# A change to a kernel

A Trainium2 kernel in raw Bass. Each change is traced through the code before it is run; then its result is given, and at the end why.

## The inputs

From the reference program:

~~~python
kernel_name = 'mk_decoder_postln_d2_seqx_r4_9d2732'
~~~

The reference program's inputs, by name, type and shape:

~~~text
x: float32 [4, 512, 256]
ctx_512: float32 [4, 1601, 128]
L0_attn_in_proj_weight: float32 [768, 256]
L0_attn_in_proj_bias: float32 [768]
L0_attn_out_proj_weight: float32 [256, 256]
L0_attn_out_proj_bias: float32 [256]
L0_xattn_Wq: float32 [256, 256]
L0_xattn_bq: float32 [256]
L0_xattn_Wk: float32 [128, 256]
L0_xattn_bk: float32 [256]
L0_xattn_Wv: float32 [128, 256]
L0_xattn_bv: float32 [256]
L0_ffn_w_router: float32 [16, 256]
L0_ffn_gate_up_proj: float32 [16, 256, 1024]
L0_ffn_down_proj: float32 [16, 512, 256]
L0_ffn_w_gate: float32 [512, 256]
L0_ffn_w_up: float32 [512, 256]
L0_ffn_w_down: float32 [256, 512]
L1_attn_wq_w: float32 [256, 256]
L1_attn_wq_b: float32 [256]
L1_attn_wk_w: float32 [256, 256]
L1_attn_wk_b: float32 [256]
L1_attn_wv_w: float32 [256, 256]
L1_attn_wv_b: float32 [256]
L1_attn_wo_w: float32 [256, 256]
L1_attn_wo_b: float32 [256]
L1_xattn_Wq: float32 [256, 256]
L1_xattn_bq: float32 [256]
L1_xattn_Wk: float32 [128, 256]
L1_xattn_bk: float32 [256]
L1_xattn_Wv: float32 [128, 256]
L1_xattn_bv: float32 [256]
L1_xattn_Wo: float32 [256, 256]
L1_xattn_bo: float32 [256]
L1_ffn_Wq: float32 [256, 256]
L1_ffn_routers: float32 [255, 256]
L1_ffn_leaf_keys: float32 [256, 256]
L1_ffn_leaf_values: float32 [256, 256]
L1_ffn_Wout_w: float32 [256, 256]
L1_ffn_Wout_b: float32 [256]
~~~

## The kernel

This version passes the check below. Parts that the changes do not touch are left out, as marked.

~~~python
from contextlib import ExitStack
import numpy as np
import concourse.bass as bass
from concourse import mybir
F32 = mybir.dt.float32
BF16 = mybir.dt.bfloat16
I32 = mybir.dt.int32
ALU = mybir.AluOpType
ACT = mybir.ActivationFunctionType
AX = mybir.AxisListType.X
P = 128
B, L, D = 4, 512, 256
# ... lines 13 to 15 left out
KD = D // P
# ... lines 17 to 21 left out
BANK = 512
# ... lines 23 to 25 left out
GROUPS = B * H // G
# ... lines 27 to 38 left out
CHUNKS = T // 2
# ... lines 40 to 44 left out
class Tail:
    def __init__(self, env, c, name, banks, tiles, kc, behind=0, inputs=True, copied=False, slots=None, scaled=False):
        self.env, self.tiles, self.kc, self.banks, self.behind = env, tiles, kc, banks, behind
# ... lines 48 to 51 left out
        sb, sem = env.alloc(c)
# ... lines 53 to 64 left out
        self.s_xb = sem(name + "_xb")
# ... lines 66 to 69 left out
        self.s_rstd = sem(name + "_rstd")
# ... lines 71 to 75 left out
        at = self.banks[which] * BANK + c % self.slots[which] * width
        return self.env.PS[:, at:at + width]
    def free(self, engine, sem, c, ring=None):
# ... lines 79 to 81 left out
    def pool_residual(self, pool, c, add):
        x = self.env.x
        for t in self.tiles(c):
            last = pool.tensor_tensor(x[:, t, :], x[:, t, :], add(t), ALU.add)
        last.then_inc(self.s_xb, 1)
# ... lines 87 to 122 left out
    def dve_add(self, dve, c):
        dve.wait_ge(self.s_pr, c + 1)
        dve.wait_ge(self.s_xb, c + 1)
        r = self.r[:, c % self.ring, :, :]
        dve.tensor_tensor(r, r, self.x_chunk(c), ALU.add).then_inc(self.s_r, 1)
    def dve_sum(self, dve, c, biased=True):
        dve.wait_ge(self.s_proj, c + 1)
        if biased:
            dve.wait_ge(self.s_xb, c + 1)
        self.free(dve, self.s_xn, c)
        dve.tensor_tensor(self.r[:, c % self.ring, :, :], self.ps(1, c).rearrange("p (t n) -> p t n", t=self.tc),
                          self.x_chunk(c), ALU.add).then_inc(self.s_r, 1)
    def dve_stats(self, dve, c, ready=None):
# ... lines 136 to 144 left out
        dve.tensor_scalar(self.ve[:, u, :], self.mv[:, u, :, 1], EPS, None, ALU.add).then_inc(self.s_ve, 1)
    def pool_rstd(self, pool, c):
        u = c % self.ring
        pool.wait_ge(self.s_ve, c + 1)
        pool.tensor_tensor(self.rstd[:, u, :], self.ve[:, u, :], self.env.mhalf[:, 0:self.tc], ALU.pow).then_inc(self.s_rstd, 1)
    def dve_apply(self, dve, c):
        u = c % self.ring
        dve.wait_ge(self.s_rstd, c + 1)
# ... lines 153 to 156 left out
    def dve_offset(self, dve, c):
        u = c % self.ring
        dve.wait_ge(self.s_rstd, c + 1)
# ... lines 160 to 196 left out
class Split:
    def __init__(self, env, c, name, width, bias, dst, slots, ring, rope=None, width_of=None):
        self.env, self.width, self.bias, self.dst, self.rope, self.ring = env, width, bias, dst, rope, ring
# ... lines 200 to 202 left out
        sb, sem = env.alloc(c)
# ... lines 204 to 233 left out
    def dve_rot(self, dve, n, full, ps_a, ps_b):
# ... lines 235 to 239 left out
        dve.scalar_tensor_tensor(self.ta[:, u, :], ps_a, ba, self.rope(n)[0], ALU.add, ALU.mult)
        dve.scalar_tensor_tensor(self.tb[:, u, :], ps_b, bb, self.rope(n)[1], ALU.add, ALU.mult).then_inc(self.s_rot, 1)
    def dve_rest(self, dve, n, ps=None):
# ... lines 243 to 249 left out
        else:
            dve.scalar_tensor_tensor(self.rest[:, u, 0:self.width_of(n)], ps, self.bias(n), self.parts[:, u, 0, 0:self.width_of(n)],
                                     ALU.add, ALU.subtract).then_inc(self.s_rest, 1)
    def pool_whole(self, pool, n):
# ... lines 254 to 257 left out
        pool.tensor_tensor(self.whole[:, u, :], self.ta[:, n % 2, :], self.tb[:, n % 2, :], ALU.add).then_inc(self.s_whole, 1)
# ... lines 259 to 263 left out
    def sp_out(self, sp, n):
        sp.wait_ge(self.s_lo, n + 1)
        for dst, parts in zip(self.dst(n), self.slots(n)):
            for s0, slots, j, same in slot_runs(parts):
                src = self.parts[:, n % self.ring, j:j + (1 if same else slots), 0:self.width_of(n)]
                if same:
                    src = src.to_broadcast([P, slots, self.width_of(n)])
# ... lines 271 to 275 left out
class WholeKeys:
    KH = -(-CTX // 2)
    PIECES = 2 * B * KD
    def __init__(self, env, c):
        self.env = env
        sb, sem = env.alloc(c)
# ... lines 282 to 307 left out
class KeyParts:
    def __init__(self, env, c):
        self.env = env
        sb, sem = env.alloc(c)
# ... lines 312 to 355 left out
class Values:
    def __init__(self, env, c, name, items, dst):
        self.env, self.items, self.dst = env, items, dst
        sb, sem = env.alloc(c)
# ... lines 360 to 394 left out
def l0_attn(nc, env):
    w, PS = env.w, env.PS
# ... lines 397 to 405 left out
    with ExitStack() as c_:
        sb, sem = env.alloc(c_)
        tail = Tail(env, c_, "t0", (2, 0, 2), tiles, KD, copied=True)
        keys = WholeKeys(env, c_)
        val = Values(env, c_, "xv", vitems, env.vx)
# ... lines 411 to 448 left out
        with nc.Block() as block:
# ... lines 450 to 628 left out
            def _(pool):
# ... lines 630 to 634 left out
                for i in range(0, ETILES, ZR):
                    n = min(ZR, ETILES - i)
                    pool.dma_start(env.xg[i * P:(i + n) * P, :].rearrange("(a p) n -> p a n", p=P),
                                   zt[:, :].unsqueeze(1).to_broadcast([P, n, D])).then_inc(s_zd, 16)
                pool.wait_ge(s_wa, 16 * (len(env.loads["a"]) - 2))
                for c in range(TB):
                    tail.pool_residual(pool, c, lambda t: w["a0_bout"])
# ... lines 642 to 645 left out
            def _(dve):
# ... lines 647 to 651 left out
                def attend(c):
                    v5 = qkv[:, c % 2, :, :].rearrange("p s (h n) -> p s h n", n=3 * HD)
                    dve.wait_ge(s_qkv, B * (c + 1))
                    for s in range(B):
                        pr = prod[:, s % 2, :, :].rearrange("p t (h d) -> p t h d", d=HD)
                        link(dve.tensor_tensor(pr, v5[:, s, :, 0:HD].unsqueeze(1).to_broadcast([P, B, H, HD]),
                                               v5[:, :, :, HD:2 * HD], ALU.mult))
                        last = dve.tensor_reduce(sc[:, s, :, :].rearrange("p t h -> p (t h)"),
                                                 prod[:, s % 2, :, :].rearrange("p t (h d) -> p (t h) d", d=HD), AX, ALU.add)
                    link(last)
                    link(dve.tensor_reduce(mx[:, :, :], sc[:, :, :, :].rearrange("p s t h -> p s h t"), AX, ALU.max))
                    dve.tensor_tensor(sc[:, :, :, :], sc[:, :, :, :],
                                      mx[:, :, :].unsqueeze(2).to_broadcast([P, B, B, H]),
# ... lines 665 to 669 left out
                    link(dve.tensor_reduce(sm[:, :, :], ex[:, :, :, :].rearrange("p s t h -> p s h t"), AX, ALU.add))
                    link(dve.reciprocal(rs[:, :, :], sm[:, :, :]))
                    link(dve.tensor_tensor(ex[:, :, :, :], ex[:, :, :, :],
                                           rs[:, :, :].unsqueeze(2).to_broadcast([P, B, B, H]), ALU.mult))
                    if c >= 2:
                        dve.wait_ge(tail.s_cT_ps, c - 1)
                    for s in range(B):
                        pr = prod[:, s % 2, :, :].rearrange("p t (h d) -> p t h d", d=HD)
                        m = dve.tensor_tensor(pr, ex[:, s, :, :].unsqueeze(3).to_broadcast([P, B, H, HD]),
# ... lines 679 to 684 left out
                        link(dve.tensor_tensor(half[:, :, :], prod[:, s % 2, 0:2, :], prod[:, s % 2, 2:4, :], ALU.add))
                        last = dve.tensor_tensor(cx[:, c % 2, s, :], half[:, 0, :], half[:, 1, :], ALU.add)
# ... lines 687 to 696 left out
                link(dve.scalar_tensor_tensor(brow[:, 0, :], bpart[:, 1, :], env.ident[0:3, 1:2], brow[:, 0, :], ALU.mult, ALU.add))
                dve.scalar_tensor_tensor(bparts[:, :], brow[:, 1, :], env.ident[0:3, 2:3], brow[:, 0, :],
                                         ALU.mult, ALU.add).then_inc(s_bp, 1)
# ... lines 700 to 702 left out
                dve.tensor_copy(bkb[:, :, :], w["c0_bk"].unsqueeze(2).to_broadcast([P, KD, P])).then_inc(s_bkb, 1)
# ... lines 704 to 707 left out
def l0_xattn(nc, env):
    w, PS = env.w, env.PS
# ... lines 710 to 713 left out
    env.logits = M_PS[:, P:P + T * E]
    with ExitStack() as c_:
        sb, sem = env.alloc(c_)
        ctx_sb = sb("ctx_sb", [P, B, CT, CD], F32)
        kp = KeyParts(env, c_)
# ... lines 719 to 753 left out
        s_xb = sem("c0_xb")
# ... lines 755 to 757 left out
        s_rstd = sem("c0_rstd")
# ... lines 759 to 761 left out
        env.s_fw = sem("f_w")
# ... lines 763 to 765 left out
        with nc.Block() as block:
# ... lines 767 to 909 left out
            def _(pool):
                pool.wait_ge(s_cq, 1)
                for t in range(T):
                    last = pool.tensor_tensor(env.x[:, t, :], env.x[:, t, :], w["c0_bv"], ALU.add)
                last.then_inc(s_xb, 1)
                for t in range(T):
# ... lines 916 to 918 left out
                    pool.tensor_tensor(rstd[:, :], ve[:, :], env.mhalf[:, 0:1], ALU.pow).then_inc(s_rstd, 1)
            @block.vector
            def _(dve):
# ... lines 922 to 932 left out
                def shift(t):
# ... lines 934 to 936 left out
                    link(dve.tensor_tensor(top[:, t:t + 1], mxs[:, t:t + 1], cq[:, t:t + 1], ALU.add))
                    dve.tensor_tensor(nb[:, t:t + 1], cq[:, t:t + 1], top[:, t:t + 1], ALU.subtract).then_inc(s_nb, 1)
                def norm(t):
                    dve.wait_ge(s_pr, t + 1)
                    link(dve.reciprocal(rinv[:, t:t + 1], rsum[:, t:t + 1]))
                    if t == 0:
                        dve.wait_ge(s_xb, 1)
                    dve.wait_ge(s_ops, t + 1)
                    dve.scalar_tensor_tensor(r[:, t % 2, :], O_PS[:, 0:D], rinv[:, t:t + 1], env.x[:, t, :],
                                             ALU.mult, ALU.add).then_inc(s_r, 1)
# ... lines 947 to 949 left out
                    dve.tensor_scalar(ve[:, :], mv[:, 1:2], EPS, None, ALU.add).then_inc(s_ve, 1)
                    dve.wait_ge(s_rstd, t + 1)
                    dve.tensor_scalar(env.x[:, t, :], r[:, t % 2, :], mv[:, 0:1], rstd[:, 0:1],
                                      ALU.subtract, ALU.mult).then_inc(s_xn, 1)
                for t in range(T):
                    last = dve.tensor_tensor_reduce(byc[:, t, :], env.x[:, t, :], crow[:, 0:D], 1.0, 0.0,
                                                    ALU.mult, ALU.add, cx[:, t:t + 1])
                link(last)
                dve.tensor_scalar(cq[:, :], cx[:, :], crow[:, D:D + 1], None, ALU.add).then_inc(s_cq, 1)
# ... lines 959 to 968 left out
def l0_ffn(nc, env, hb):
    w, PS = env.w, env.PS
    R = 3
    with ExitStack() as c_:
        sb, sem = env.alloc(c_)
# ... lines 974 to 1027 left out
        with ExitStack() as c2:
            sb2, sem2 = env.alloc(c2)
# ... lines 1030 to 1067 left out
            with nc.Block() as block:
# ... lines 1069 to 1192 left out
                def _(dve):
# ... lines 1194 to 1198 left out
                    te = lambda a: a.unsqueeze(2).to_broadcast([P, T, E])
                    ie = iota.unsqueeze(1).to_broadcast([P, T, E])
# ... lines 1201 to 1204 left out
                    link(dve.scalar_tensor_tensor(lg[:, :, :], lt[:, :, :], float(E), ie, ALU.mult, ALU.add))
# ... lines 1206 to 1208 left out
                    for t in range(T):
                        ins = dve.tensor_tensor(pre[:, t + 1, :], pre[:, t, :], oh[:, t, :], ALU.add)
# ... lines 1211 to 1215 left out
                    link(dve.tensor_scalar(e1[:, :], en[:, :], 1.0, None, ALU.add))
# ... lines 1217 to 1219 left out
                    link(dve.tensor_tensor(nt3[:, :, :], PS[:, BANK + E:BANK + 2 * E].unsqueeze(2).to_broadcast([P, E, E]),
                                           thr.unsqueeze(1).to_broadcast([P, E, E]), ALU.is_gt))
                    link(dve.tensor_reduce(nt[:, :], nt3[:, :, :], AX, ALU.add))
                    link(dve.tensor_copy(cs[:, 0, E:2 * E], nt[:, :]))
                    for n in range(4):
                        a, b, d = n % 2, (n + 1) % 2, 1 << n
                        link(dve.tensor_tensor(cs[:, b, E:2 * E], cs[:, a, E:2 * E], cs[:, a, E - d:2 * E - d], ALU.add))
                    end = cs[:, 0, E:2 * E]
                    link(dve.tensor_tensor(le[:, :, :], end[0:1, :].unsqueeze(1).to_broadcast([1, ETILES, E]),
                                           iota32[0:1, :].unsqueeze(2).to_broadcast([1, ETILES, E]), ALU.is_le))
                    link(dve.tensor_reduce(tf[:, :], le[:, :, :], AX, ALU.add))
# ... lines 1231 to 1234 left out
                    link(dve.scalar_tensor_tensor(sbase[:, :], st[:, :], float(P), PS[:, BANK:BANK + E], ALU.mult, ALU.add))
                    link(dve.tensor_tensor(lt[:, :, :], pre[:, 0:T, :], sbase[:, :].unsqueeze(1).to_broadcast([P, T, E]), ALU.add))
                    link(dve.tensor_tensor(lg[:, :, :], lt[:, :, :], oh[:, :, :], ALU.mult))
                    link(dve.tensor_reduce(sf[:, :], lg[:, :, :], AX, ALU.add))
                    dve.tensor_copy(slot[:, :], sf[:, :]).then_inc(s_slot, 1)
                    for n in range(2, ROUTE_ITEMS):
                        for t in range((n - 2) * TB, min((n - 1) * TB, T)):
                            dve.tensor_scalar(xs[:, t, :], env.x[:, t, :], sg[:, t:t + 1], None, ALU.mult).then_inc(s_xs, 1)
                        shared_dve(dve, n)
                    def hidden(j, u):
                        dve.wait_ge(s_g, j + 1)
                        if j >= R:
                            dve.wait_ge(s_yps, j - R + 1)
                        dve.tensor_tensor(ht[:, u, :, :].rearrange("p f n -> p (f n)"), sgt[:, j % 2, :],
                                          GU(j)[:, F:2 * F], ALU.mult).then_inc(s_h, 1)
                    def out(j, u):
                        dve.wait_ge(s_yps, j + 1)
                        if j >= R:
                            dve.wait_ge(s_yo[u], 16 * (j // R))
                        dve.tensor_copy(yt[:, u, :], Y_PS[:, 0:D]).then_inc(s_y, 1)
                    hidden(0, 0)
                    for j in range(1, ETILES):
                        hidden(j, j % R)
                        out(j - 1, (j - 1) % R)
                        if j in after_tile:
                            shared_dve(dve, after_tile[j])
                    out(LAST, LAST % R)
        env.next_layer()
        return combine_and_prepare(nc, env, hT, xs, slot, hb)
def combine_and_prepare(nc, env, hT, xs, slot, hb):
    w, PS = env.w, env.PS
    LAG, AHEAD = 4, 3
    LOADS = (6, 8, 10)
    LATE = 12
    blocks = [(b, name, m) for b in range(B) for name in ("q", "k") for m in range(KD)]
    REST = range(len(blocks) - KD, len(blocks))
# ... lines 1271 to 1280 stand in the diff
            return w["s_b" + name][:, m:m + 1], w["s_b" + name][:, 1 - m:2 - m]
        def dst(n):
            b, name, m = blocks[n]
            rows = (env.qs if name == "q" else env.ks).rearrange("(b h s m d) l -> b m s h d l", b=B, h=H, s=len(SLOTS[name]), m=KD)
            return [rows[b][m][s] for s in range(len(SLOTS[name]))]
        val = Values(env, c_, "sv", [(b, tuple(range(TB)), P) for b in range(B)], env.vs)
        sp_ = Split(env, c_, "sqk", L, bias, dst, lambda n: [(part,) for part in SLOTS[blocks[n][1]]], 4,
                    rope=lambda n: (env.cos, env.sin_neg if blocks[n][2] == 0 else env.sin))
        pair = lambda item: PS[:, (4 + 2 * (item % 2)) * BANK:(6 + 2 * (item % 2)) * BANK]
        item_of = lambda n: 3 * (n // 4) + n % 4 // KD
        def item_free(pe, item):
            b, what = divmod(item - 2, 3)
            if b >= 0:
                pe.wait_ge(val.s_v, b + 1) if what == 2 else sp_.freed(pe, 4 * b + KD * what + 1)
        def store(sp, n):
            if n % 4 == 3:
                val.sp_out(sp, n // 4)
            sp_.sp_out(sp, n)
        with nc.Block() as block:
            @block.gpsimd
            def _(pool):
                def gather(c):
                    for t in PAIR_TILES(c):
                        pool.indirect_dma_start(out=xs[:, t, :], out_offset=None, in_=env.yg,
                                                in_offset=bass.IndirectOffsetOnAxis(ap=slot[:, t:t + 1], axis=0)
                                                ).then_inc(s_ga[c], 16)
                for c in range(AHEAD):
                    gather(c)
                for c in range(STEPS):
                    if c < CHUNKS:
                        tail.pool_rstd(pool, c)
                    if c + AHEAD < CHUNKS:
                        gather(c + AHEAD)
                    if c == LAG - 2:
                        val.pool_init(pool)
                    for n in blocks_at(c):
                        sp_.pool_whole(pool, n)
                    for n in blocks_at(c - 1):
                        if n not in REST:
                            sp_.pool_lo(pool, n)
# ... lines 1321 to 1326 stand in the diff
                    if 2 <= c < CHUNKS + 2:
                        tail.pe_out(pe, c - 2)
                    for n in blocks_at(c):
                        b, name, m = blocks[n]
                        if m == 0:
                            pe.wait_ge(tail.s_xT, TB // 2 * (b + 1))
                            item_free(pe, item_of(n))
                        for k in range(KD):
                            last = pe.matmul(pair(item_of(n))[:, m * L:(m + 1) * L], w["s_w" + name][:, k, m * P:(m + 1) * P],
                                             env.xT[:, k, b * L:(b + 1) * L], start=(k == 0), stop=(k == KD - 1))
                        last.then_inc(sp_.s_full, 1)
                        if n % 4 == 3:
                            item_free(pe, 3 * b + 2)
                            for j in range(TB):
                                t = b * TB + j
                                for k in range(KD):
                                    last = pe.matmul(pair(3 * b + 2)[:, j * D:(j + 1) * D], env.xT[:, k, t * P:(t + 1) * P],
                                                     w["s_wv"][:, k, :], start=(k == 0), stop=(k == KD - 1))
                            last.then_inc(val.s_full, 1)
            @block.scalar
            def _(act):
                for c in range(STEPS):
                    if 2 <= c < CHUNKS + 2:
                        tail.act_out(act, c - 2)
                    if len(blocks_at(c - 1)) and blocks_at(c - 1)[-1] % 4 == 3:
                        b = blocks_at(c - 1)[-1] // 4
                        val.act_copy(act, b, pair(3 * b + 2))
                    for n in blocks_at(c - 1):
                        if n not in REST:
                            sp_.act_mid(act, n)
                    for n in blocks_at(c):
                        if n not in REST:
# ... lines 1359 to 1365 stand in the diff
                        dve.wait_ge(tail.s_r, c + 1)
                        dve.wait_ge(s_ga[c], 16 * 2)
                        dve.tensor_tensor(tail.r[:, u, :, :], tail.r[:, u, :, :], xs[:, 2 * c:2 * c + 2, :],
                                          ALU.add).then_inc(s_all, 1)
                        tail.dve_stats(dve, c, ready=s_all)
                    if 1 <= c <= CHUNKS:
                        tail.dve_apply(dve, c - 1)
                    for n in blocks_at(c):
                        m = blocks[n][2]
                        ps = pair(item_of(n))
                        sp_.dve_rot(dve, n, n - m + KD, ps[:, m * L:(m + 1) * L], ps[:, (1 - m) * L:(2 - m) * L])
                    for n in blocks_at(c - 1):
                        if n not in REST:
                            sp_.dve_rest(dve, n)
            @block.sync
            def _(sp):
                def load(g):
                    hb.load_q(sp, g, g)
                    hb.load_k(sp, g, g)
                for n in range(LATE):
                    if n == LOADS[0]:
                        sp_.sp_end(sp, 4)
                    if n in LOADS:
                        load(LOADS.index(n))
                    store(sp, n)
    return LaterKeys(sp_, val, store, range(LATE, len(blocks)), REST)
class LaterKeys:
    def __init__(self, split, val, store, late, rest):
        self.split, self.val, self.store, self.late, self.rest = split, val, store, late, rest
    def landed(self, engine, b):
        engine.wait_ge(self.val.s_out[b % 2], 16 * TB * (b // 2 + 1))
    def stored(self, engine):
        self.split.sp_end(engine, self.rest[-1] + 1)
        self.val.sp_end(engine)
class HeadBuffers:
    RING = 3
    def __init__(self, env, c, name, NK, causal, qp, kp, vp, Q=None):
# ... lines 1403 to 1405 left out
        sb, _ = env.alloc(c)
        self.K = sb(name + "_K", [P, self.RING, G * NK], BF16)
        self.Q = Q if Q is not None else sb(name + "_Q", [P, self.RING, G, L], BF16)
    def grow(self, env, c, name, ring):
        sb, sem = env.alloc(c)
# ... lines 1411 to 1446 left out
        self.env, self.tail, self.split = env, tail, split
# ... lines 1448 to 1450 left out
        env, (b, m) = self.env, divmod(n, KD)
# ... lines 1452 to 1472 left out
def heads_loop(nc, env, name, hb, OT, keys=None, queries=None):
    PS = env.PS
# ... lines 1475 to 1512 left out
    with ExitStack() as c:
        sb, sem = env.alloc(c)
# ... lines 1515 to 1543 left out
        with nc.Block() as block:
# ... lines 1545 to 1582 left out
            def _(pool):
# ... lines 1584 to 1591 left out
                def reload_v(g, u):
                    pool.wait_ge(s_pv, g * KT + (PR + KT))
                    load_v(g + R, u)
                def triangle(g, kt):
                    pool.wait_ge(s_exp, g * PAIRS + (kt + 1) * (G // 2))
                    square = Pr[:, kt, :, 0:P]
                    pool.affine_select(square, square, [[0, G], [1, P]], ALU.is_ge, 0.0, base=0,
                                       channel_multiplier=-1).then_inc(s_tri, 1)
                if not causal:
                    for n in LATER:
                        queries.split.pool_lo(pool, n)
                    queries.stored(pool)
                for g in range(R):
                    load_v(g, g)
                def parts(g):
                    pool.wait_ge(s_cuts, g + 1)
                    if g:
                        pool.wait_ge(s_1, shift_at(g - 1) + 1)
                    pool.tensor_copy(mh[:, :, 0, :], by(g)).then_inc(s_step, 1)
                    pool.wait_ge(s_step, g + 1)
                    pool.tensor_tensor(mh[:, :, 1, :], by(g), mh[:, :, 0, :], ALU.subtract).then_inc(s_mh, 1)
                if not causal:
                    for g in range(GROUPS):
                        if 2 <= g <= GROUPS - R + 1:
                            reload_v(g - 2, (g - 2) % R)
                        parts(g)
                    return
                for n in keys.rest:
                    keys.split.pool_lo(pool, n)
                pool.wait_ge(keys.split.s_lo, keys.rest[-1] + 1)
                for u in range(hb.RING, R):
                    hb.ones(pool, u).then_inc(s_ones, 1)
                pool.wait_ge(s_ones, R - hb.RING)
                for g in range(GROUPS):
                    for kt in range(KT):
# ... lines 1627 to 1632 stand in the diff
                    if place >= R1 and place - R1 in by_scalar:
                        pe.wait_ge(s_mrow, by_scalar[place - R1] + 1)
                    elif place >= R1:
                        pe.wait_ge(s_1free, reduced(place - R1))
                def unit(g, u, n, first):
                    if n == 0:
                        pe.wait_ge(hb.s_kq[u], 16 * hb.LOADS * (first + 1))
                    bank_free(at(g, n))
                    h, qt, e = units[n]
                    tile, to, out = base(h), place(h, 0), bank(at(g, n))
                    if qt is None:
                        for t in range(TB):
                            last = pe.matmul(out[:, t * LEFT:(t + 1) * LEFT],
                                             hb.q(u)[tile:tile + HALF, to, t * P:(t + 1) * P],
                                             hb.k(u)[tile:tile + HALF, to, cut[e]:NK], start=True, stop=True,
                                             tile_position=(tile, 0))
                    else:
                        width = (qt + 1) * P if causal else cut[e + 1] - cut[e]
                        last = pe.matmul(out[:, 0:width], hb.q(u)[tile:tile + HALF, to, qt * P:(qt + 1) * P],
                                         hb.k(u)[tile:tile + HALF, to, cut[e]:cut[e] + width], start=True, stop=True,
                                         tile_position=(tile, 0))
                    last.then_inc(s_1, 1)
                def shift(g):
                    bank_free(shift_at(g))
                    pe.wait_ge(s_mh, g + 1)
                    pe.matmul(M_PS(g), mh[:, :, :, :].rearrange("p o e c -> p (o e c)"), env.identb,
                              start=True, stop=True).then_inc(s_1, 1)
                def scores(g, u, kt, h, first):
                    p = (kt * G + h) // 2
                    if p == 0:
                        pe.wait_ge(s_mq[u], 32 * (first + 1))
                    if g or p >= 2:
                        pe.wait_ge(s_exp, g * PAIRS + (p - 1))
                    r = rows(kt)
                    w_ = L - q0(kt)
# ... lines 1668 to 1727 left out
            def _(act):
                def output(g):
                    act.wait_ge(s_pv, g * KT + (PR + KT))
                    act.activation(OT[:, g:g + 1, :].rearrange("p g n -> p (g n)"), O_PS, ACT.Copy).then_inc(s_ot, 1)
# ... lines 1732 to 1769 left out
            def _(dve):
                def unit(g, n):
# ... lines 1772 to 1778 left out
                    elif causal:
                        k1 = (qt + 1) * P
                        dve.tensor_tensor_reduce(src[:, 0:k1], src[:, 0:k1], env.later[:, L - k1:L], 1.0, -3e38,
                                                 ALU.add, ALU.max, mx[:, g % 2, col + qt:col + qt + 1]).then_inc(s_1free, 1)
                    else:
                        dve.tensor_reduce(part[:, g % 2, col + qt, e:e + 1], src[:, 0:cut[e + 1] - cut[e]], AX, ALU.max).then_inc(s_1free, 1)
                def of_cuts(g):
                    dve.wait_ge(s_1free, reduced(at(g, U - 1)))
                    if g >= 2:
                        dve.wait_ge(s_mh, g - 1)
                    dve.tensor_reduce(mx[:, g % 2, :], part[:, g % 2, :, :], AX, ALU.max, negate=True).then_inc(s_cuts, 1)
                def high(g):
                    dve.wait_ge(s_1free, reduced(at(g, U - 1)))
                    dve.tensor_scalar(mh[:, :, 0, :], by(g), -1.0, None, ALU.mult).then_inc(s_step, 1)
                def low(g):
                    dve.wait_ge(s_step, g + 1)
                    dve.scalar_tensor_tensor(mh[:, :, 1, :], by(g), -1.0, mh[:, :, 0, :], ALU.mult, ALU.subtract).then_inc(s_mh, 1)
                def shift(g):
                    dve.wait_ge(s_1, shift_at(g) + 1)
                    dve.tensor_copy(mrow[:, :], M_PS(g)).then_inc(s_1free, 1)
                for g in range(GROUPS):
                    for n in range(U):
                        unit(g, n)
                        if causal and (g, n) in rest_after:
                            keys.split.dve_rest(dve, rest_after[g, n])
                        if not causal and not g and n in split_after:
                            queries.split.dve_rest(dve, split_after[n], queries.ps(split_after[n]))
                        if g and n == 0 and not causal:
                            of_cuts(g - 1)
                        if causal and g and n == BEHIND - 3:
                            high(g - 1)
                        if causal and g and n == BEHIND - 2:
                            low(g - 1)
                        if causal and g and n == BEHIND:
                            shift(g - 1)
                if causal:
                    high(GROUPS - 1)
                    low(GROUPS - 1)
# ... lines 1817 to 1823 stand in the diff
    blocks_at = lambda c: range((c - 5) // 2 * KD, (c - 3) // 2 * KD) if queries and c in (5, 7) else ()
    with ExitStack() as c_:
        sb, sem = env.alloc(c_)
        tail = Tail(env, c_, name, (2, 4, 2), PAIR_TILES, KD, behind=3)
        if queries:
            sp_ = Split(env, c_, "xq", L, lambda n: w["x_bq"][:, n % KD:n % KD + 1],
                        lambda n: [a.rearrange("(n p s) l -> n p s l", p=P, s=PROD)[n] for a in env.qx], lambda n: Q_PARTS, 4)
            later = LaterQueries(env, tail, sp_)
            hb.semaphores(sem, "xa")
            s_wd = sem("l1_wd")
            s_ones = sem("l1_ones")
# ... lines 1835 to 1845 stand in the diff
        with nc.Block() as block:
            @block.tensor
            def _(pe):
                def by_query(t):
                    b, i = divmod(t, TB)
                    if t >= 2:
                        pe.wait_ge(s_cx, t - 1)
                    for g in range(G):
                        last = pe.transpose(PS[:, (t % 2) * BANK + g * P:(t % 2) * BANK + (g + 1) * P],
                                            OT[:, b * G + g, i * P:(i + 1) * P], env.ident)
                    last.then_inc(s_ops, 1)
# ... lines 1857 to 1869 stand in the diff
                            by_query(t)
                    for n in blocks_at(c):
                        query_block(n)
                    if 3 <= c < CHUNKS + 3:
                        pe.wait_ge(tail.s_cT, min(c, CHUNKS))
                        tail.pe_out(pe, c - 3)
                    if 1 <= c <= CHUNKS:
                        tail.pe_proj(pe, c - 1, lambda k: wo[:, k, :])
                    if c < CHUNKS:
                        tail.pe_in(pe, c, lambda i: cx[:, (2 * c + i) % 4, :], lambda i: pe.wait_ge(s_cx, 2 * c + i + 1))
            @block.scalar
            def _(act):
                for c in range(STEPS):
                    for n in blocks_at(c):
                        sp_.act_hi(act, n, Q_PS(n))
                    if 3 <= c < CHUNKS + 3:
                        tail.act_out(act, c - 3)
                    if c < CHUNKS:
                        tail.act_in(act, c)
                    for n in blocks_at(c):
# ... lines 1890 to 1901 stand in the diff
                        tail.pool_rstd(pool, c - 1)
                    for n in blocks_at(c):
                        sp_.pool_lo(pool, n)
            @block.vector
            def _(dve):
                def context(t):
                    if t >= 4:
                        dve.wait_ge(tail.s_cT_ps, t // 2 - 1)
                    o = PS[:, (t % 2) * BANK:(t % 2 + 1) * BANK].rearrange("p (h n) -> p h n", n=VW)
                    dve.wait_ge(s_ops, t + 1)
                    dve.reciprocal(rc[:, t % 2, :], o[:, :, HD:HD + 1].rearrange("p h n -> p (h n)")).then_inc(s_rc, 1)
# ... lines 1913 to 1921 stand in the diff
                            context(t)
# ... lines 1923 to 1929 stand in the diff
            if queries:
                @block.sync
                def _(sp):
                    def keys(g):
                        sp.wait_ge(s_ones, 2 * g + 2)
                        hb.load_k(sp, g, g)
                    keys(0)
                    for dst, src in env.loads["d"]:
                        sp.dma_start(dst, src).then_inc(s_wd, 16)
                    keys(1)
                    for n in range(KD):
                        sp_.sp_out(sp, n)
                    sp_.sp_end(sp, KD)
                    hb.load_q(sp, 0, 0)
                    for n in range(KD, 2 * KD):
                        sp_.sp_out(sp, n)
                    sp.wait_ge(s_wd, 16 * len(env.loads["d"]))
    return later if queries else None
def l1_out(nc, env, OT, wo, bo, bv):
    w, PS = env.w, env.PS
    M = D
    NG = M - 1
    DEPTH = 8
    PER = TB // len(PAIR_TILES(0))
    GATES, LEAVES, TREE, END = 4, 5, 7, 9
    STEPS = CHUNKS + END
    with ExitStack() as c_:
        sb, sem = env.alloc(c_)
        proj = Tail(env, c_, "t4", (2, 4, 2), PAIR_TILES, KD, behind=3, slots=(2, 1, 2), scaled=True)
        tree = Tail(env, c_, "t5", (6, 7, 5), PAIR_TILES, KD, slots=(1, 1, 1), scaled=True)
        rc = sb("t4_rc", [P, 2, H], F32)
        cx = sb("t4_cx", [P, 4, D], F32)
        bvb = sb("t4_bvb", [P, KD, P], F32)
        wr = sb("wr", [P, KD, M], F32)
        lw = sb("lw", [P, KD, D], F32)
# ... lines 1965 to 1967 left out
        s_bvb = sem("t4_bvb")
        s_bps = sem("t4_bps")
        s_bias = sem("t4_bias")
# ... lines 1971 to 1980 left out
        B_PS = PS[:, 7 * BANK:7 * BANK + D]
        O_PS = lambda t: PS[:, t % 2 * BANK:(t % 2 + 1) * BANK]
        G_PS = PS[:, 5 * BANK:6 * BANK]
        at = lambda s, behind: s - behind if 0 <= s - behind < CHUNKS else None
        with nc.Block() as block:
            @block.tensor
            def _(pe):
                def by_query(t):
# ... lines 1989 to 1991 left out
                    for g in range(G):
                        last = pe.transpose(O_PS(t)[:, g * P:(g + 1) * P], OT[:, b * G + g, i * P:(i + 1) * P], env.ident)
# ... lines 1994 to 2005 left out
                pe.wait_ge(s_bvb, 1)
                for k in range(KD):
                    last = pe.matmul(B_PS, bvb[:, k, :], wo[:, k, :], start=(k == 0), stop=(k == KD - 1))
                last.then_inc(s_bps, 1)
                for s in range(STEPS):
                    if s < CHUNKS:
                        for t in PAIR_TILES(s):
                            by_query(t)
                    if at(s, 3) is not None:
                        pe.wait_ge(proj.s_cT, min(s, CHUNKS))
                        proj.pe_out(pe, s - 3)
                    if at(s, 1) is not None:
                        proj.pe_proj(pe, s - 1, lambda k: wo[:, k, :])
# ... lines 2019 to 2034 left out
                    if s < CHUNKS:
                        proj.pe_in(pe, s, lambda i: cx[:, (2 * s + i) % 4, :], lambda i: pe.wait_ge(s_cx, 2 * s + i + 1))
            @block.scalar
            def _(act):
# ... lines 2039 to 2047 left out
                for s in range(STEPS):
# ... lines 2049 to 2058 left out
                    if s < CHUNKS:
# ... lines 2060 to 2068 left out
            def _(pool):
                pool.wait_ge(s_bias, 1)
                for s in range(STEPS):
                    if s < CHUNKS:
                        proj.pool_residual(pool, s, lambda t: bo)
# ... lines 2074 to 2077 left out
                    if at(s, 4) is not None:
                        pool.wait_ge(proj.s_xT_ps, s - 3)
                        tree.pool_residual(pool, s - 4, lambda t: w["d_bout"])
            @block.vector
            def _(dve):
# ... lines 2083 to 2087 left out
                def context(t):
# ... lines 2089 to 2094 left out
                    dve.tensor_tensor(cx[:, t % 4, :].rearrange("p (h d) -> p h d", d=HD), o[:, :, 0:HD],
                                      rc[:, t % 2, :].unsqueeze(2).to_broadcast([P, H, HD]), ALU.mult).then_inc(s_cx, 1)
                def leaves(b):
# ... lines 2098 to 2101 left out
                    for level in range(1, DEPTH):
                        n = 1 << level
                        dst = leaf[:, b % 2, :, :] if level == DEPTH - 1 else lp[:, level % 2, :, 0:2 * n]
                        last = dve.tensor_tensor(dst.rearrange("p t (n e) -> p t n e", e=2),
                                                 above.unsqueeze(3).to_broadcast([P, TB, n, 2]),
# ... lines 2107 to 2111 left out
                dve.tensor_copy(bvb[:, :, :], bv.unsqueeze(2).to_broadcast([P, KD, P])).then_inc(s_bvb, 1)
                dve.wait_ge(s_bps, 1)
                dve.tensor_tensor(bo, B_PS, bo, ALU.add).then_inc(s_bias, 1)
                for s in range(STEPS):
                    if s < CHUNKS:
# ... lines 2117 to 2120 left out
                    if at(s, 1) is not None:
                        proj.dve_sum(dve, s - 1)
# ... lines 2123 to 2127 left out
                    if at(s, TREE + 1) is not None:
                        tree.dve_sum(dve, s - TREE - 1)
                        tree.dve_stats(dve, s - TREE - 1)
            @block.sync
            def _(sp):
                for c in range(CHUNKS):
# ... lines 2134 to 2137 left out
                sp.wait_ge(s_out, 16 * CHUNKS)
CF = 3 * P + 2 * E + ETILES + 4 * L
CF_FIRST = 3 * P + 2 * E + ETILES
MATS = {
# ... lines 2142 to 2144 left out
    "s_wq": (D, D, "1"), "s_wk": (D, D, "1"), "s_wv": (D, D, "1"), "s_wo": (D, D, "1"),
# ... lines 2146 to 2148 left out
ROWS = {"a0_bout": "a", "c0_bv": "c", "s_bo": "1", "x_bo": "1", "d_bout": "d"}
COLS = {"x_bk": "a", "c0_bq": "c", "c0_bk": "c", "s_bq": "1", "s_bk": "1", "x_bq": "1", "s_bv": "1", "x_bv": "1"}
def build(nc, d):
    env = Env()
    env.d = d
    with ExitStack() as ctx:
        layer_sems = []
        def alloc(c):
            def sb(name, shape, dt):
                return c.enter_context(nc.sbuf_tensor(name, shape, dt))
            def sem(name, keep=False):
                handle = nc.alloc_semaphore(name)
                if not keep:
                    layer_sems.append(handle)
                return handle
            return sb, sem
# ... lines 2165 to 2177 left out
        env.alloc, env.next_layer = alloc, next_layer
        sb, sem = alloc(ctx)
        scratch = lambda name, shape, dt: nc.dram_tensor(name, shape, dt, kind="Internal").ap()
        env.kw = scratch("kw", (B * D, CTX), F32)
        env.kx = scratch("kx", (B * D, 3, CTX), BF16)
        env.qx = scratch("qx", (2, B * H * HALF, L), BF16)
        env.vx = scratch("vx", (GROUPS, CTX, G * VW), F32)
        env.ks = scratch("ks", (B * D * len(SLOTS["k"]), L), BF16)
        env.qs = scratch("qs", (B * D * len(SLOTS["q"]), L), BF16)
        env.vs = scratch("vs", (GROUPS, L, G * VW), F32)
        env.xg = scratch("xg", (ETILES * P, D), F32)
        env.yg = scratch("yg", (ETILES * P, D), F32)
        env.xg_t = env.xg.rearrange("(j p) n -> j p n", p=P)
        env.yg_t = env.yg.rearrange("(j p) n -> j p n", p=P)
        env.gu_t, env.dn_t = d["f_gu"], d["f_dn"]
        psum = ctx.enter_context(nc.psum_tensor("psum", [P, 8 * BANK], F32))
        env.PS = psum[:, :]
        env.x = sb("x_sb", [P, T, D], F32)
        env.xT = sb("xT_sb", [P, KD, N], F32)
        env.cf = sb("cf_sb", [P, CF], F32)
        env.cb = sb("cb_sb", [P, P], BF16)
        mh = sb("mhalf", [P, TB], F32)
        env.mhalf = mh[:, :]
        at = 0
# ... lines 2202 to 2205 left out
        env.ident, env.tri, env.ones, env.iota16, env.thr16, env.iota32, env.cos, env.sin, env.sin_neg, env.later = parts
        env.identb = env.cb[:, :]
        env.w, env.loads = {}, {"a": [], "c": [], "f": [], "1": [], "d": []}
        def weights(layer, c, region=None):
            sbw, _ = alloc(c)
# ... lines 2211 to 2229 left out
            for name, l in ROWS.items():
                if l == layer:
                    t = sbw(name + "_sb", [P, D], F32)
                    env.w[name] = t[:, :]
                    env.loads[layer].append((t[:, :], d[name].partition_broadcast(P)))
            for name, l in COLS.items():
                if l == layer:
                    t = sbw(name + "_sb", [P, KD], F32)
                    env.w[name] = t[:, :]
                    env.loads[layer].append((t[:, :], d[name]))
        big = sb("big_weights", [P, 3 * KD * F], F32)
        weights("f", ctx, big)
        with ExitStack() as c0:
            sbc, _ = alloc(c0)
            ctxT_sb = sbc("ctxT_sb", [CD, B * CTX], F32)
            env.ctxT = ctxT_sb
            env.wf = sbc("wf", [P, KD * CD + 1], F32)
            env.crow = sbc("crow", [P, D + 1], F32)
            weights("c", c0)
            with ExitStack() as c1:
                weights("a", c1)
                l0_attn(nc, env)
            l0_xattn(nc, env)
        weights("1", ctx)
        stacks = lambda a: lambda g, half: a[half].rearrange("(g h r) n -> g r h n", g=GROUPS, r=HALF)[g]
        kx_part = lambda g, j: env.kx.rearrange("(g h d) j n -> j g d h n", g=GROUPS, d=HD)[j][g]
        def slots(a, name):
            rows = a.rearrange("(g h r) l -> g r h l", g=GROUPS, h=G)
            return lambda g, half: rows[g][HD * FIRST_SLOT[name][half]:HD * FIRST_SLOT[name][half] + HALF]
        sa = HeadBuffers(env, ctx, "sa", L, True, slots(env.qs, "q"), slots(env.ks, "k"), env.vs)
        later_keys = l0_ffn(nc, env, sa)
        weights("d", ctx, big)
        with ExitStack() as c1:
            sb1, _ = alloc(c1)
            OT = sb1("OT", [P, GROUPS, L], F32)
# ... lines 2265 to 2271 stand in the diff
    f = np.zeros((P, CF), np.float32)
    i = np.arange(P)
    at = 0
    def put(a):
        nonlocal at
        f[:, at:at + a.shape[1]] = a
        at += a.shape[1]
    put(np.eye(P, dtype=np.float32))
    put((i[:, None] < i[None, :]).astype(np.float32))
    put(np.ones((P, P), np.float32))
    put(np.tile(np.arange(E, dtype=np.float32), (P, 1)))
    put(np.tile(P * np.arange(E, dtype=np.float32), (P, 1)))
    put(np.tile(np.arange(ETILES, dtype=np.float32), (P, 1)))
    frac = (2 * np.arange(HD // 2) / HD).astype(np.float32)
    scale = np.power(np.float32(2500), frac).astype(np.float32)
    angle = np.arange(L).astype(np.float32)[None, :] / scale[:, None]
    cos, sin = np.cos(angle).astype(np.float32), np.sin(angle).astype(np.float32)
    for table in (cos, sin, -sin):
        put(np.tile(table, (2 * P // HD, 1)))
    put(np.where(i[:, None] >= np.arange(P - L, P)[None, :], 0.0, -1e30).astype(np.float32))
    return f
def kernel(**inputs):
    import concourse.bacc as bacc
    from concourse.bass_utils import run_bass_kernel_spmd
    a = {k: np.asarray(v) for k, v in inputs.items()}
    c = np.ascontiguousarray
    cols = lambda v: c(v.reshape(KD, P).T)
    halves = np.arange(D).reshape(H, 2, HD // 2).transpose(1, 0, 2).reshape(-1)
    cf = constants()
    arrays = {
        "x": c(a["x"].reshape(N, D)), "xT": c(a["x"].reshape(N, D).T), "ctx": c(a["ctx_512"]),
        "ctxT": c(a["ctx_512"].reshape(B * CTX, CD).T), "cf": cf,
        "a0_in": c(a["L0_attn_in_proj_weight"].T), "a0_bin": c(a["L0_attn_in_proj_bias"]),
        "a0_out": c(a["L0_attn_out_proj_weight"].T), "a0_bout": c(a["L0_attn_out_proj_bias"]),
        "c0_wqT": c(a["L0_xattn_Wq"].T), "c0_bq": cols(a["L0_xattn_bq"]), "c0_wkT": c(a["L0_xattn_Wk"].T),
# ... lines 2307 to 2311 left out
        "s_bv": cols(a["L1_attn_wv_b"]), "s_wo": c(a["L1_attn_wo_w"]), "s_bo": c(a["L1_attn_wo_b"]),
# ... lines 2313 to 2326 left out
~~~

## The check

Each version is built for the chip and then run in the instruction-level simulator with its race detector on. The run must end, and the outputs must be finite and agree with the reference within bounds. A version can fail by a data race, a semaphore race, a deadlock, NaN or inf, wrong values, a read of memory that it has not written, or a refusal by the build. The simulator fills memory that was never written with NaN and refuses most reads of bytes that still belong to an earlier tile.

## Change 1, to the kernel above

~~~diff
--- before.py
+++ after.py
@@ -1271,10 +1271,15 @@
     STEPS = LAG + len(blocks) // KD + 1
     blocks_at = lambda c: range((c - LAG) * KD, (c - LAG + 1) * KD) if 0 <= (c - LAG) * KD < len(blocks) else ()
     with ExitStack() as c_:
-        _, sem = env.alloc(c_)
+        sb, sem = env.alloc(c_)
         tail = Tail(env, c_, "t2", (0, 0, 2), PAIR_TILES, FC, inputs=False)
         hb.semaphores(sem, "sa")
         s_all = sem("f_all")
+        bvb = sb("s_bvb_sb", [P, KD, P], F32)
+        s_bvb = sem("s_bvb")
+        s_bps = sem("s_bps")
+        s_bias = sem("s_bias")
+        B_PS = PS[:, 7 * BANK:7 * BANK + D]
         s_ga = [sem(f"f_ga{c}", keep=True) for c in range(CHUNKS)]
         def bias(n):
             b, name, m = blocks[n]
@@ -1321,6 +1326,13 @@
             @block.tensor
             def _(pe):
                 for c in range(STEPS):
+                    if c == 2:
+                        pe.wait_ge(s_bvb, 1)
+                        for k in range(KD):
+                            last = pe.matmul(B_PS, bvb[:, k, :], w["s_wo"][:, k, :], start=(k == 0), stop=(k == KD - 1))
+                        last.then_inc(s_bps, 1)
+                    if c == LAG:
+                        pe.wait_ge(s_bias, 1)
                     if c < CHUNKS:
                         tail.pe_proj(pe, c, lambda k: w["f_wd"][:, k, :],
                                      lambda i, k: hT[:, k, (2 * c + i) * P:(2 * c + i + 1) * P])
@@ -1359,7 +1371,11 @@
                             sp_.act_hi(act, n, None)
             @block.vector
             def _(dve):
+                dve.tensor_copy(bvb[:, :, :], w["s_bv"].unsqueeze(2).to_broadcast([P, KD, P])).then_inc(s_bvb, 1)
                 for c in range(STEPS):
+                    if c == LAG - 1:
+                        dve.wait_ge(s_bps, 1)
+                        dve.tensor_tensor(w["s_bo"], B_PS, w["s_bo"], ALU.add).then_inc(s_bias, 1)
                     if c < CHUNKS:
                         u = c % tail.ring
                         tail.dve_sum(dve, c, biased=False)
@@ -1627,6 +1643,7 @@
                         triangle(g, kt)
                         if kt == 1 and 1 <= g <= GROUPS - R:
                             reload_v(g - 1, (g - 1) % R)
+                    pool.tensor_tensor(env.x[:, g, :], env.x[:, g, :], env.w["s_bo"], ALU.add)
             @block.tensor
             def _(pe):
                 def bank_free(place):
@@ -1817,7 +1834,7 @@
                     shift(GROUPS - 1)
                 else:
                     of_cuts(GROUPS - 1)
-def heads_tail(nc, env, name, OT, wo, bo, bv, hb=None):
+def heads_tail(nc, env, name, OT, wo, hb=None):
     w, PS = env.w, env.PS
     queries = hb is not None
     STEPS = CHUNKS + 3
@@ -1835,11 +1852,6 @@
         Q_PS = lambda n: PS[:, (6 + n % 2) * BANK:(7 + n % 2) * BANK]
         rc = sb(name + "_rc", [P, 2, H], F32)
         cx = sb(name + "_cx", [P, 4, D], F32)
-        bvb = sb(name + "_bvb", [P, KD, P], F32)
-        s_bvb = sem(name + "_bvb")
-        s_bps = sem(name + "_bps")
-        s_bias = sem(name + "_bias")
-        B_PS = PS[:, 7 * BANK:7 * BANK + D]
         s_ops = sem(name + "_ops")
         s_rc = sem(name + "_rc")
         s_cx = sem(name + "_cx")
@@ -1857,13 +1869,7 @@
                 def query_block(n):
                     if n >= 2:
                         sp_.freed(pe, n - 2)
-                    else:
-                        pe.wait_ge(s_bias, 1)
                     later.project(pe, n, Q_PS(n))
-                pe.wait_ge(s_bvb, 1)
-                for k in range(KD):
-                    last = pe.matmul(B_PS, bvb[:, k, :], wo[:, k, :], start=(k == 0), stop=(k == KD - 1))
-                last.then_inc(s_bps, 1)
                 for c in range(STEPS):
                     if c < CHUNKS:
                         for t in PAIR_TILES(c):
@@ -1890,12 +1896,8 @@
                         sp_.act_mid(act, n)
             @block.gpsimd
             def _(pool):
-                pool.wait_ge(s_bias, 1)
                 for c in range(STEPS):
-                    if c < CHUNKS:
-                        tail.pool_residual(pool, c, lambda t: bo)
                     if queries and c < 2 * hb.RING:
-                        pool.wait_ge(tail.s_xb, c + 1)
                         hb.ones_tile(pool, c // 2, c % 2).then_inc(s_ones, 1)
                         pool.wait_ge(s_ones, c + 1)
                     if 1 <= c <= CHUNKS:
@@ -1913,9 +1915,6 @@
                     dve.wait_ge(s_rc, t + 1)
                     dve.tensor_tensor(cx[:, t % 4, :].rearrange("p (h d) -> p h d", d=HD), o[:, :, 0:HD],
                                       rc[:, t % 2, :].unsqueeze(2).to_broadcast([P, H, HD]), ALU.mult).then_inc(s_cx, 1)
-                dve.tensor_copy(bvb[:, :, :], bv.unsqueeze(2).to_broadcast([P, KD, P])).then_inc(s_bvb, 1)
-                dve.wait_ge(s_bps, 1)
-                dve.tensor_tensor(bo, B_PS, bo, ALU.add).then_inc(s_bias, 1)
                 for c in range(STEPS):
                     if c < CHUNKS:
                         for t in PAIR_TILES(c):
@@ -1923,7 +1922,7 @@
                     if 2 <= c < CHUNKS + 2:
                         tail.dve_apply(dve, c - 2)
                     if 1 <= c <= CHUNKS:
-                        tail.dve_sum(dve, c - 1)
+                        tail.dve_sum(dve, c - 1, biased=False)
                         tail.dve_stats(dve, c - 1)
                     for n in blocks_at(c):
                         sp_.dve_rest(dve, n, Q_PS(n))
@@ -2265,7 +2264,7 @@
             heads_loop(nc, env, "sa", sa, OT, keys=later_keys)
             with ExitStack() as c2:
                 xa = HeadBuffers(env, c2, "xa", CTX, False, stacks(env.qx), kx_part, env.vx, Q=sa.Q)
-                later = heads_tail(nc, env, "t3", OT, env.w["s_wo"], env.w["s_bo"], env.w["s_bv"], xa)
+                later = heads_tail(nc, env, "t3", OT, env.w["s_wo"], xa)
                 heads_loop(nc, env, "xa", xa, OT, queries=later)
             l1_out(nc, env, OT, env.w["x_wo"], env.w["x_bo"], env.w["x_bv"])
 def constants():
~~~

### Trace

1. The diff, hunk by hunk.
- Hunk 1, `combine_and_prepare`: binds `sb`; adds `bvb` ([P, KD, P] fp32, 1 KiB per partition), semaphores `s_bvb`, `s_bps`, `s_bias`, and `B_PS` = bank 7, columns 0:256.
- Hunk 2, PE: at c == 2 two matmuls into `B_PS`; at c == LAG a wait on `s_bias`.
- Hunk 3, DVE: broadcast copy of `w["s_bv"]` into `bvb`; at c == 3 `s_bo = B_PS + s_bo`.
- Hunk 4, `heads_loop`, Pool, causal path: per g, `env.x[:, g, :] += s_bo`, with no wait and no increment.
- Hunks 5 to 7, `heads_tail`: drops `bo`, `bv`, `bvb`, three semaphores, the bias matmuls and `pe.wait_ge(s_bias, 1)`.
- Hunk 8, Pool: drops the `s_bias` wait, `pool_residual` and the wait on `tail.s_xb`.
- Hunks 9 and 10, DVE: drops the bias copy and add; `dve_sum(..., biased=False)`.
- Hunk 11: the call is adapted.

2. Constants. KD = 256 // 128 = 2, TB = L / P = 4, T = B·L / P = 16, CHUNKS = 8. In `combine_and_prepare` there are 4·2·2 = 16 blocks, STEPS = 4 + 8 + 1 = 13, and `blocks_at(c)` is empty for c < 4.

3. Does the hunk 4 loop cover all 16 tiles? It runs g over GROUPS = B·H // G. H and G are in lines left out. `by_query` transposes G blocks of P columns into one bank, so G·128 ≤ 512, and `context` views that bank as `(h n)` with n = VW and multiplies by `rc` of shape [P, H], so H·VW = 512. `env.vx` rows are G·VW wide, one transposed block per group, so G·VW = 128 per block. `OT[:, b * G + g, ...]` has GROUPS rows for B sequences, so GROUPS = B·G and H = G². With H·VW = G·128: VW = 128 / G. G = 4 gives H = 16, VW = 32, HD = 16 (HD + 1 ≤ VW holds), GROUPS = 16. G = 2 would give H = 4, HD = 64, VW = 64, where `o[:, :, HD:HD + 1]` is out of range. So GROUPS = 16 = T; g = 0 … 15 each gets the bias once, the same set the removed `pool_residual` covered over 8 chunks of 2.

4. Are `s_bv`, `s_wo`, `s_bo` loaded before the new, earlier reads? `weights("1", ctx)` allocates them before `l0_ffn` and queues them in `env.loads["1"]`. `combine_and_prepare` already reads `s_wq`, `s_wk`, `s_wv`, `s_bq`, `s_bk` from that list, and its printed PE, DVE and SP bodies hold no wait on a load semaphore; its SP body issues no weight load. The loads therefore belong to an earlier block, and `env.next_layer()` stands between. Whether that block waits for every entry of the list, `s_wo`, `s_bv`, `s_bo` included, is in lines left out. Nothing printed shows them arriving later: `heads_tail` loads only `env.loads["d"]`.

5. Bank 7 in `combine_and_prepare`. The tail has banks (0, 0, 2); `pair(item)` covers banks 4–5 for even items and 6–7 for odd. Tail slot counts are left out, but the tail must stay below bank 4, which `pair(0)` uses. Timeline: c = 2, PE writes bank 7 after `s_bvb` ≥ 1; c = 3, DVE reads it after `s_bps` ≥ 1, the increment sitting on the last matmul. First other use: c = 4 has n = 0, 1, item 0, banks 4–5; c = 5 has n = 2, 3, item_of = 1, with n = 3 writing `pair(1)[:, 512:1024]` = bank 7. PE has passed `pe.wait_ge(s_bias, 1)` at c = 4, so DVE's read is complete. The Trainium skill, "PSUM — Partial Sum Buffer", requires two engines to be kept apart per bank × quadrant; that wait provides it. ACT reaches banks 6–7 only through `val.act_copy` for item 5 and later. `start=(k == 0)` opens the group, alone in its bank.

6. Can the new waits close a cycle? PE at c = 2 needs `s_bvb`, incremented by DVE's first instruction, which waits on nothing. DVE at c = 3 needs `s_bps`; PE reaches the head of c = 2 after `pe_proj(0)` and `pe_proj(1)`, which need at most DVE's c = 0 work. PE at c = 4 needs `s_bias`; DVE reaches the head of c = 3 after `dve_sum(2)` (needs `pe_proj(2)`, issued at c = 2) and `dve_apply(1)` (needs Pool's `pool_rstd(1)`, which needs only `s_ve` ≥ 2). Each semaphore takes one increment and is waited at 1. The chain is acyclic.

7. Operands. The DVE add has one PSUM input and one SBUF input, fp32. The matmul is [128,128]ᵀ × [128,256] into 256 fp32 columns of one bank. The Pool add touches SBUF only, [128, 256] each. All three forms appear in the removed code with the same shapes.

8. DVE neighbours. The copy into `bvb` is followed by `dve_sum(0)`, which touches `r`, PSUM and `x`. The `s_bo` add comes after `dve_apply(1)` and before `dve_sum(3)`; neither touches `s_bo`. In this block `s_bo` has no other accessor.

9. The Pool add in `heads_loop`. It reads `s_bo`, written by DVE in the previous block, and reads and writes `env.x[:, g, :]`, last written by `dve_apply` of tail t2 in that block. The printed code relies on block ends for such hand-overs: `l0_xattn`'s first DVE reads of `env.x` carry no wait. Within `heads_loop`, the printed code touches, among others, K, Q, V, `Pr`, `part`, `mx`, `mh`, `mrow`, `OT`; `keys.rest` work uses the split buffers. `env.x` does not appear; `xT` was produced in the earlier block, before the bias is added. Neighbours: before it `triangle(g, KT − 1)` on `Pr`, after it `triangle(g + 1, 0)`, which waits on `s_exp`. Tiles g = 0, 7, 15 are disjoint, so no add reads another's output. The non-causal path returns earlier, so the bias is not added twice.

10. Who waits for the last add, g = 15? It has no increment. Its reader is `dve_sum` in `heads_tail`, chunk 7, and tile 0's reader is chunk 0; both now lack the `s_xb` wait. The end of the `heads_loop` block orders them. Whether block exit drains Pool's datapath is not in the printed lines, and the Trainium skill does not say. The printed kernel has final instructions whose own increment no printed line waits for, such as the last `output(g)` into `OT`, read in `heads_tail` with no wait on `s_ot`; if block exit orders completed engine work, that covers both this read and the add.

11. Waits removed in `heads_tail`. `pe.wait_ge(s_bias, 1)` guarded bank 7 before `Q_PS(1)`; bank 7 has no earlier user in that block now. `pool.wait_ge(tail.s_xb, c + 1)` separated `pool_residual` from `ones_tile`; the former is gone. Each `ones_tile` is still followed by `pool.wait_ge(s_ones, c + 1)`. The `xa` buffers may reuse bytes from `heads_loop`'s scope, separated by the block end, which the old `s_bias` wait did not strengthen. `s_xb` is never incremented and, with `biased=False`, never waited on; `dve_add` is not called.

12. Values. x + (bv·wo + bo) + proj is computed in the same order and precision as before. Space grows by 1 KiB in one scope and shrinks in another.

13. Weighing. No fault is certain on the printed lines. The riskiest new access is DVE's read of bank 7 against PE's write at n = 3, closed by `pe.wait_ge(s_bias, 1)` at c == LAG. Open points are the unsignalled Pool add, resting on the block end, and the arrival of `s_wo`, `s_bv`, `s_bo`, resting on unprinted waits; either would show as a data race. The forecast is a pass.

Verdict before the run: it passes the check (chance of passing: 77 in 100).

### Result

The version failed with a data race.

~~~text
RaceCondition: Serialization hazard (Pool instruction with Q7 core 2 writing SBUF partitions 32-47 then Pool instruction with Q7 core 0 writing SBUF partitions 32-47): the earlier instruction is Pool instruction #296 and engine Pool is only synchronized with Pool instructions through #295 when the current instruction issues; two Q7 cores both reading, or both writing, the same 16 SBUF partitions at the same time can corrupt data and hang the Pool engine (seen on trn2 hardware). Make the Pool engine wait for the earlier instruction's completion before it issues the current one.
Earlier instruction:
I-9518 :  PL TensorTensor wait:S[t3_ve]>=1 out=[dt.float32@t3_rstd_set:[[4, 128], [1, 2]]] in=[dt.float32@t3_ve_set:[[4, 128], [1, 2]], dt.float32@mhalf_set:[[4, 128], [1, 2]]] op=AluOpType.pow  update:S[t3_rstd]++1
Current instruction:
I-9519 :  PL Memset out=[dt.float32@xa_K_set+310594:[[9606, 32], [1, 1601]]] mode=Const constant=1065369472  update:S[l1_ones]++1
~~~

## Trying a fix

The earlier instruction, #296, is `tail.pool_rstd(pool, 0)`: it waits for `t3_ve` >= 1 and writes `t3_rstd` over 128 partitions, so Q7 core 2 has partitions 32-47. The current one is the Memset of `hb.ones_tile` on `xa_K`, 32 partitions long, whose core 0 has 32-47. `pool_rstd(0)` is issued at c = 1, and c = 2 goes straight to `ones_tile`. The change removed `pool_residual` and `pool.wait_ge(tail.s_xb, c + 1)`, which had waited for an add issued after that power. Pool must again wait for its last `pool_rstd` before `ones_tile`. When c starts, `pool_rstd` 0 to c - 2 are issued, so `s_rstd` reaches c - 1. The same gap stands at c = 3, 4 and 5. After `ones_tile`, the wait on `s_ones` already guards the other direction.

~~~diff
--- before.py
+++ after.py
@@ -1899,4 +1899,6 @@
                 for c in range(STEPS):
                     if queries and c < 2 * hb.RING:
+                        if c >= 2:
+                            pool.wait_ge(tail.s_rstd, c - 1)
                         hb.ones_tile(pool, c // 2, c % 2).then_inc(s_ones, 1)
                         pool.wait_ge(s_ones, c + 1)
~~~

At c = 2 to 5 Pool waits for exactly the powers it has issued, 1 to 4, so no `ones_tile` can overlap one. Each is already ahead in Pool's own order, so the wait adds no cycle and no space. The first `ones_tile` follows the block end and was not reported. What remains is a later fault that this message hid, such as another order that the removed `s_bias` or `s_xb` waits supplied; a pass is likelier. Chance of passing: 86 in 100.

The patched version passed the check.

The pass confirms that waiting for the preceding power before `ones_tile` clears the reported hazard, and that the rest of change 1 holds under this check; the patched version was not run on a chip. The patch cures the fault and keeps the whole change. It gives up the overlap of `ones_tile` with that power at c = 2 to 5. No run tested those four trips separately. The message shows the partitions of the memset at c = 2 only; that the trips at c = 3, 4 and 5 had the same gap rests on the body of `ones_tile`, which is left out.

## Why change 1 failed

The deciding rule comes from the message: two Q7 cores must not both write, or both read, one group of 16 partitions at once, even in different buffers. The cores are counted from the operand's start partition, so the power, which starts at partition 0, and the memset, which starts at 32, give partitions 32-47 to different cores. The Trainium skill, "GPSIMD Engine Reference", confirms that consecutive Pool instructions are no barrier between cores. Before change 1 the `s_xb` wait protected the pair. On trn2 such a meeting has been seen to corrupt data and hang the engine, as the message says; whether the cores meet depends on timing.

The trace in hindsight. Step 11 closed wrongly: "`pool.wait_ge(tail.s_xb, c + 1)` separated `pool_residual` from `ones_tile`; the former is gone." It assumed that the wait guarded only that pair, and checked only the wait after `ones_tile`. No step ran the new Pool loop by hand.

The body of `ones_tile`, with its partition range, is left out, but the printed code signalled the need. The removed wait had no data reason, since `pool_residual` writes `env.x` and `ones_tile` is a method of `hb`. Also, `heads_loop` fences `hb.ones` on both sides with `pool.wait_ge(keys.split.s_lo, keys.rest[-1] + 1)` and `pool.wait_ge(s_ones, R - hb.RING)`.

Step 13 therefore named the wrong riskiest access. Its two open points, the unsignalled Pool add and the loads of `s_wo`, `s_bv`, `s_bo`, stand unchanged in the patched version and drew no report from the simulator.

To carry over. When a change removes a wait from the Pool queue, or adds or moves a Pool instruction, rerun that queue by hand. Look for an earlier Pool instruction that now stands unwaited before a later one while their operands start at different partitions, so that two cores both read or both write the same 16 partitions, even in different buffers. Pool compute instructions whose operands all start at the same partition do not meet in this way. A wait with no data reason in front of a Pool instruction may be keeping the Q7 cores apart.
